# Filling the padding of the q and k DRAM scratch buffers during the layer-1 weight preparation

A Trainium2 kernel in Tile, reviewed for correctness before it was run.

## The reference

~~~python
import numpy as np
import jax
import jax.numpy as jnp
def _softmax(x, axis=-1):
    return jax.nn.softmax(x, axis=axis)
def _gelu(x):
    return jax.nn.gelu(x, approximate=True)
def _silu(x):
    return jax.nn.silu(x)
def _sigmoid(x):
    return jax.nn.sigmoid(x)
def _layernorm(x, axis=-1, eps=1e-05):
    m = jnp.mean(x, axis=axis, keepdims=True)
    v = jnp.var(x, axis=axis, keepdims=True)
    return (x - m) / jnp.sqrt(v + eps)
def _scatter_add(tgt, idx, src, axis=0):
    return tgt.at[idx].add(src)
def _segment_sum(src, seg, n):
    return jax.ops.segment_sum(src, seg, n)
kernel_name = 'mk_seq_postln_d2_jaxref_r4_2f2ebc'
def setup_inputs(seed: int=0):
    np.random.seed(seed)
    _w = jnp.asarray
    def _L0_attn_setup():
        import jax, jax.numpy as jnp
        import numpy as np
        B, T, C, NH = (8, 256, 256, 16)
        HD = C // NH
        EPS = 1e-05
        def _decay_mask(nh, t, dtype):
            gamma = 1.0 - 2.0 ** (-5.0 - jnp.arange(nh, dtype=jnp.float32))
            idx = jnp.arange(t)
            diff = idx[:, None] - idx[None, :]
            mask = diff >= 0
            pow_ = gamma[:, None, None] ** jnp.where(mask, diff, 0).astype(jnp.float32)
            return (jnp.where(mask[None], pow_, 0.0).astype(dtype), gamma.astype(dtype))
        def _reference_tuple_inner(x, past_kv, W_qkv, gn_weight, gn_bias):
            b, t, c = x.shape
            nh = gn_weight.shape[0]
            hd = c // nh
            qkv = x @ W_qkv
            q, k, v = jnp.split(qkv, 3, axis=2)
            split_heads = lambda u: u.reshape(b, t, nh, hd).transpose(0, 2, 1, 3)
            q, k, v = (split_heads(q), split_heads(k), split_heads(v))
            decay, gamma = _decay_mask(nh, t, x.dtype)
            ret = jnp.einsum('bhtd,bhsd->bhts', q, k) * decay
            inner = jnp.einsum('bhts,bhsd->bhtd', ret, v)
            inner_decay = float(nh * hd)
            cross = jnp.einsum('bhtd,hde->bhte', q, past_kv) * inner_decay
            r = inner + cross
            current_kv = gamma[:, None, None] * past_kv + jnp.einsum('bhtd,bhte->bhde', k, v)
            current_kv = current_kv.mean(axis=0)
            y = r.transpose(0, 1, 3, 2)
            mu = y.mean(axis=(1, 2, 3), keepdims=True)
            var = y.var(axis=(1, 2, 3), keepdims=True)
            yn = (y - mu) * jax.lax.rsqrt(var + EPS)
            yn = yn * gn_weight[None, :, None, None] + gn_bias[None, :, None, None]
            out = yn.transpose(0, 3, 1, 2).reshape(b, t, c)
            return (out, current_kv)
        key = jax.random.key(seed)
        k1, k2, k3 = jax.random.split(key, 3)
        x = jax.random.normal(k1, (B, T, C), dtype=jnp.float32)
        past_kv = jax.random.normal(k2, (NH, HD, HD), dtype=jnp.float32) * 0.1
        W_qkv = jax.random.normal(k3, (C, 3 * C), dtype=jnp.float32) * 0.02
        gn_weight = jnp.ones((NH,), dtype=jnp.float32)
        gn_bias = jnp.zeros((NH,), dtype=jnp.float32)
        return {'x': x, 'past_kv': past_kv, 'W_qkv': W_qkv, 'gn_weight': gn_weight, 'gn_bias': gn_bias}
    _L0_attn_in = _L0_attn_setup()
    def _L0_ffn_setup():
        import jax, jax.numpy as jnp
        import numpy as np
        EPS = 1e-06
        LN_EPS = 1e-05
        def _absmean_core(W):
            gamma = jnp.mean(jnp.abs(W)) + EPS
            Ws = W / gamma
            Wq = jnp.sign(Ws) * jnp.minimum(jnp.round(jnp.abs(Ws)), 1.0)
            return (Wq, gamma)
        @jax.custom_vjp
        def absmean(W):
            return _absmean_core(W)[0]
        def _absmean_fwd(W):
            Wq, gamma = _absmean_core(W)
            return (Wq, gamma)
        def _absmean_bwd(gamma, g):
            return (g / gamma,)
        absmean.defvjp(_absmean_fwd, _absmean_bwd)
        def layernorm(x, w, b, eps=LN_EPS):
            mu = jnp.mean(x, axis=-1, keepdims=True)
            var = jnp.mean((x - mu) ** 2, axis=-1, keepdims=True)
            return (x - mu) * jax.lax.rsqrt(var + eps) * w + b
        key = jax.random.key(seed)
        k1, k2, k3 = jax.random.split(key, 3)
        d, h = (256, 1024)
        B, T = (8, 512)
        return {'x': jax.random.normal(k1, (B, T, d), jnp.float32), 'W_fc': jax.random.normal(k2, (h, d), jnp.float32), 'ln_w': jnp.ones((h,), jnp.float32), 'ln_b': jnp.zeros((h,), jnp.float32), 'W_proj': jax.random.normal(k3, (d, h), jnp.float32)}
    _L0_ffn_in = _L0_ffn_setup()
    def _L1_attn_setup():
        import jax, jax.numpy as jnp
        import numpy as np
        EPS = float(np.finfo(np.float32).eps)
        B, S, F_, E, H = (8, 1024, 256, 256, 16)
        HD = E // H
        LAYER = 1
        LAMBDA_INIT = 0.8 - 0.6 * float(np.exp(-0.3 * (LAYER - 1)))
        SCALE = 1.0 / float(np.sqrt(E // 2))
        def _rms(x, g):
            return x * jax.lax.rsqrt(jnp.mean(x * x, axis=-1, keepdims=True) + EPS) * g
        key = jax.random.key(seed)
        ks = jax.random.split(key, 7)
        x = jax.random.normal(ks[0], (B, S, F_), jnp.float32)
        s = 0.02
        Wq = jax.random.normal(ks[1], (E, F_), jnp.float32) * s
        Wk = jax.random.normal(ks[2], (E, F_), jnp.float32) * s
        Wv = jax.random.normal(ks[3], (E, F_), jnp.float32) * s
        W1 = jax.random.normal(ks[4], (E, E), jnp.float32) * s
        W2 = jax.random.normal(ks[5], (E, E), jnp.float32) * s
        lambda_params = jnp.full((4,), 0.8, jnp.float32)
        g1 = jnp.ones((F_,), jnp.float32)
        g2 = jnp.ones((HD,), jnp.float32)
        g3 = jnp.ones((E,), jnp.float32)
        return dict(x=x, Wq=Wq, Wk=Wk, Wv=Wv, lambda_params=lambda_params, g1=g1, g2=g2, g3=g3, W1=W1, W2=W2)
    _L1_attn_in = _L1_attn_setup()
    def _L1_ffn_setup():
        import jax, jax.numpy as jnp
        import numpy as np
        NUM_GROUPS = 2
        EXPERT_CAPACITY = 160
        NUM_SELECTED = 2
        key = jax.random.key(seed)
        k1, k2, k3, k4 = jax.random.split(key, 4)
        B, S, H, E, F = (4, 512, 256, 8, 1024)
        return {'input_emb': jax.random.normal(k1, (B, S, H), dtype=jnp.float32), 'w_router': jax.random.normal(k2, (H, E), dtype=jnp.float32) * 0.02, 'wi': jax.random.normal(k3, (E, H, F), dtype=jnp.float32) * 0.02, 'wo': jax.random.normal(k4, (E, F, H), dtype=jnp.float32) * 0.02}
    _L1_ffn_in = _L1_ffn_setup()
    _d = {'L0_attn_x': _L0_attn_in['x'], 'L0_attn_past_kv': _L0_attn_in['past_kv'], 'L0_attn_W_qkv': _L0_attn_in['W_qkv'], 'L0_attn_gn_weight': _L0_attn_in['gn_weight'], 'L0_attn_gn_bias': _L0_attn_in['gn_bias'], 'L0_ffn_W_fc': _L0_ffn_in['W_fc'], 'L0_ffn_ln_w': _L0_ffn_in['ln_w'], 'L0_ffn_ln_b': _L0_ffn_in['ln_b'], 'L0_ffn_W_proj': _L0_ffn_in['W_proj'], 'L1_attn_Wq': _L1_attn_in['Wq'], 'L1_attn_Wk': _L1_attn_in['Wk'], 'L1_attn_Wv': _L1_attn_in['Wv'], 'L1_attn_lambda_params': _L1_attn_in['lambda_params'], 'L1_attn_g1': _L1_attn_in['g1'], 'L1_attn_g2': _L1_attn_in['g2'], 'L1_attn_g3': _L1_attn_in['g3'], 'L1_attn_W1': _L1_attn_in['W1'], 'L1_attn_W2': _L1_attn_in['W2'], 'L1_ffn_w_router': _L1_ffn_in['w_router'], 'L1_ffn_wi': _L1_ffn_in['wi'], 'L1_ffn_wo': _L1_ffn_in['wo']}
    _x0 = _d['L0_attn_x']
    _d['L0_attn_x'] = jax.random.normal(jax.random.fold_in(jax.random.key(seed), 1), (8, 512, 256), dtype=_x0.dtype)
    del _x0
    return _d
def reference(L0_attn_x, L0_attn_past_kv, L0_attn_W_qkv, L0_attn_gn_weight, L0_attn_gn_bias, L0_ffn_W_fc, L0_ffn_ln_w, L0_ffn_ln_b, L0_ffn_W_proj, L1_attn_Wq, L1_attn_Wk, L1_attn_Wv, L1_attn_lambda_params, L1_attn_g1, L1_attn_g2, L1_attn_g3, L1_attn_W1, L1_attn_W2, L1_ffn_w_router, L1_ffn_wi, L1_ffn_wo):
    def _L0_attn_ref(x, past_kv, W_qkv, gn_weight, gn_bias):
        import jax, jax.numpy as jnp
        import numpy as np
        B, T, C, NH = (8, 256, 256, 16)
        HD = C // NH
        EPS = 1e-05
        def _decay_mask(nh, t, dtype):
            gamma = 1.0 - 2.0 ** (-5.0 - jnp.arange(nh, dtype=jnp.float32))
            idx = jnp.arange(t)
            diff = idx[:, None] - idx[None, :]
            mask = diff >= 0
            pow_ = gamma[:, None, None] ** jnp.where(mask, diff, 0).astype(jnp.float32)
            return (jnp.where(mask[None], pow_, 0.0).astype(dtype), gamma.astype(dtype))
        def _reference_tuple_inner(x, past_kv, W_qkv, gn_weight, gn_bias):
            b, t, c = x.shape
            nh = gn_weight.shape[0]
            hd = c // nh
            qkv = x @ W_qkv
            q, k, v = jnp.split(qkv, 3, axis=2)
            split_heads = lambda u: u.reshape(b, t, nh, hd).transpose(0, 2, 1, 3)
            q, k, v = (split_heads(q), split_heads(k), split_heads(v))
            decay, gamma = _decay_mask(nh, t, x.dtype)
            ret = jnp.einsum('bhtd,bhsd->bhts', q, k) * decay
            inner = jnp.einsum('bhts,bhsd->bhtd', ret, v)
            inner_decay = float(nh * hd)
            cross = jnp.einsum('bhtd,hde->bhte', q, past_kv) * inner_decay
            r = inner + cross
            current_kv = gamma[:, None, None] * past_kv + jnp.einsum('bhtd,bhte->bhde', k, v)
            current_kv = current_kv.mean(axis=0)
            y = r.transpose(0, 1, 3, 2)
            mu = y.mean(axis=(1, 2, 3), keepdims=True)
            var = y.var(axis=(1, 2, 3), keepdims=True)
            yn = (y - mu) * jax.lax.rsqrt(var + EPS)
            yn = yn * gn_weight[None, :, None, None] + gn_bias[None, :, None, None]
            out = yn.transpose(0, 3, 1, 2).reshape(b, t, c)
            return (out, current_kv)
        return _reference_tuple_inner(x, past_kv, W_qkv, gn_weight, gn_bias)[0]
    def _L0_ffn_ref(x, W_fc, ln_w, ln_b, W_proj):
        import jax, jax.numpy as jnp
        import numpy as np
        EPS = 1e-06
        LN_EPS = 1e-05
        def _absmean_core(W):
            gamma = jnp.mean(jnp.abs(W)) + EPS
            Ws = W / gamma
            Wq = jnp.sign(Ws) * jnp.minimum(jnp.round(jnp.abs(Ws)), 1.0)
            return (Wq, gamma)
        @jax.custom_vjp
        def absmean(W):
            return _absmean_core(W)[0]
        def _absmean_fwd(W):
            Wq, gamma = _absmean_core(W)
            return (Wq, gamma)
        def _absmean_bwd(gamma, g):
            return (g / gamma,)
        absmean.defvjp(_absmean_fwd, _absmean_bwd)
        def layernorm(x, w, b, eps=LN_EPS):
            mu = jnp.mean(x, axis=-1, keepdims=True)
            var = jnp.mean((x - mu) ** 2, axis=-1, keepdims=True)
            return (x - mu) * jax.lax.rsqrt(var + eps) * w + b
        h = jnp.einsum('btd,hd->bth', x, absmean(W_fc))
        h = jax.nn.gelu(h, approximate=False)
        h = layernorm(h, ln_w, ln_b)
        return jnp.einsum('bth,dh->btd', h, absmean(W_proj))
    def _L1_attn_ref(x, Wq, Wk, Wv, lambda_params, g1, g2, g3, W1, W2):
        import jax, jax.numpy as jnp
        import numpy as np
        EPS = float(np.finfo(np.float32).eps)
        B, S, F_, E, H = (8, 1024, 256, 256, 16)
        HD = E // H
        LAYER = 1
        LAMBDA_INIT = 0.8 - 0.6 * float(np.exp(-0.3 * (LAYER - 1)))
        SCALE = 1.0 / float(np.sqrt(E // 2))
        def _rms(x, g):
            return x * jax.lax.rsqrt(jnp.mean(x * x, axis=-1, keepdims=True) + EPS) * g
        b, s_len, _ = x.shape
        xn = _rms(x, g1)
        Q = jnp.einsum('bsf,ef->bse', xn, Wq).reshape(b, s_len, H, HD)
        K = jnp.einsum('bsf,ef->bse', xn, Wk).reshape(b, s_len, H, HD)
        V = jnp.einsum('bsf,ef->bse', xn, Wv).reshape(b, s_len, H, HD)
        pQ = jax.nn.elu(Q)
        pK = jax.nn.elu(K)
        Q1, Q2 = jnp.split(pQ, 2, axis=-1)
        K1, K2 = jnp.split(pK, 2, axis=-1)
        kv1 = jnp.einsum('bshe,bshd->bsed', K1, V) * SCALE
        kv2 = jnp.einsum('bshe,bshd->bsed', K2, V) * SCALE
        w1 = jnp.einsum('bshe,bsed->bshd', Q1, kv1)
        w2 = jnp.einsum('bshe,bsed->bshd', Q2, kv2)
        lmb = jnp.exp(lambda_params[0] * lambda_params[1]) - jnp.exp(lambda_params[2] * lambda_params[3]) + LAMBDA_INIT
        attn = w1 - lmb * w2
        attn = (1.0 - LAMBDA_INIT) * _rms(attn, g2)
        attn = attn.reshape(b, s_len, E)
        attn = _rms(attn, g3) + attn
        h = jax.nn.gelu(jnp.einsum('bse,fe->bsf', attn, W1), approximate=False)
        out = jnp.einsum('bsf,ef->bse', h, W2) + attn
        return out
    def _L1_ffn_ref(input_emb, w_router, wi, wo):
        import jax, jax.numpy as jnp
        import numpy as np
        NUM_GROUPS = 2
        EXPERT_CAPACITY = 160
        NUM_SELECTED = 2
        B, S, H = input_emb.shape
        E = w_router.shape[1]
        G = NUM_GROUPS
        T = B * S // G
        C = EXPERT_CAPACITY
        K = NUM_SELECTED
        x = input_emb.reshape(G, T, H)
        router_logits = jnp.einsum('gth,he->gte', x.astype(jnp.float32), w_router.astype(jnp.float32))
        router_probs = jax.nn.softmax(router_logits, axis=-1)
        gate, idx = jax.lax.top_k(router_probs, K)
        mask = jax.nn.one_hot(idx, E, dtype=jnp.float32)
        mask_kt = jnp.swapaxes(mask, 1, 2).reshape(G, K * T, E)
        pos = jnp.cumsum(mask_kt, axis=1) * mask_kt - 1.0
        pos = jnp.swapaxes(pos.reshape(G, K, T, E), 1, 2)
        disp_k = jax.nn.one_hot(pos, C, dtype=jnp.float32) * mask[..., None]
        dispatch = disp_k.sum(axis=2)
        combine = jnp.einsum('gtk,gtkec->gtec', gate, disp_k)
        expert_in = jnp.einsum('gtec,gth->egch', dispatch, x)
        h = jax.nn.relu(jnp.einsum('egch,ehf->egcf', expert_in, wi))
        expert_out = jnp.einsum('egcf,efh->egch', h, wo)
        y = jnp.einsum('gtec,egch->gth', combine, expert_out)
        return y.reshape(B, S, H)
    x = L0_attn_x
    x = _layernorm(x + _L0_attn_ref(x, L0_attn_past_kv, L0_attn_W_qkv, L0_attn_gn_weight, L0_attn_gn_bias), axis=-1)
    x = _layernorm(x + _L0_ffn_ref(x, L0_ffn_W_fc, L0_ffn_ln_w, L0_ffn_ln_b, L0_ffn_W_proj), axis=-1)
    x = _layernorm(x + _L1_attn_ref(x, L1_attn_Wq, L1_attn_Wk, L1_attn_Wv, L1_attn_lambda_params, L1_attn_g1, L1_attn_g2, L1_attn_g3, L1_attn_W1, L1_attn_W2), axis=-1)
    x = _layernorm(x + _L1_ffn_ref(x, L1_ffn_w_router, L1_ffn_wi, L1_ffn_wo), axis=-1)
    return x
_drawn_inputs = setup_inputs
def setup_inputs(seed=0):
    import zlib
    import numpy as np
    out = dict(_drawn_inputs(seed))
    spreads = {'L0_attn_gn_weight': (1.0, 0.2),
     'L0_attn_gn_bias': (0.0, 0.1),
     'L0_ffn_ln_w': (1.0, 0.2),
     'L0_ffn_ln_b': (0.0, 0.1),
     'L1_attn_lambda_params': (0.800000011920929, 0.2),
     'L1_attn_g1': (1.0, 0.2),
     'L1_attn_g2': (1.0, 0.2),
     'L1_attn_g3': (1.0, 0.2)}
    factors = {'L1_ffn_w_router': 2.679, 'L1_ffn_wi': 3.062}
    for name, (base, spread) in spreads.items():
        noise = np.random.default_rng([zlib.crc32(name.encode()), seed]).standard_normal(out[name].shape)
        drawn = base * np.exp(spread * noise) if base else spread * noise
        out[name] = jnp.asarray(drawn.astype(out[name].dtype))
    for name, factor in factors.items():
        out[name] = (out[name] * factor).astype(out[name].dtype)
    return out
~~~

## The kernel before

This version produced NaN or inf:

~~~text
NonfiniteError: k_d0_74 has 32768 nan elements, 50%
~~~

Parts that the change does not touch are left out, as marked.

~~~python
import bisect
import heapq
from contextlib import ExitStack
import numpy as np
import concourse.bass as bass
import concourse.tile as tile
from concourse import mybir
from concourse._compat import with_exitstack
F32 = mybir.dt.float32
F32R = mybir.dt.float32r
I32 = mybir.dt.int32
AF = mybir.ActivationFunctionType
ALU = mybir.AluOpType
AX = mybir.AxisListType
PSUM = bass.MemoryType.PSUM
DRAM = bass.MemoryType.DRAM
P = 128
B, S, D = 8, 512, 256
NC = S // P
NK = D // P
H, HD = 16, 16
FF = 1024
NF = FF // P
E = 8
G = 2
NT = B * S // P
CAP = 160
TT = NT // G
TG = TT * P
NE2 = E // 2
NSLOT = NE2 * 3 * P
NJ = NSLOT // P
COLS = [P, P, 2 * CAP - 2 * P]
LN_EPS = 1e-5
RMS_EPS = float(np.finfo(np.float32).eps)
LAMBDA_INIT = 0.8 - 0.6 * float(np.exp(-0.3 * 0))
QK_SCALE = 1.0 / float(np.sqrt(D // 2))
PAST_SCALE = float(H * HD)
KEY_MIN = -87.33654
def _constants():
# ... lines 41 to 46 left out
    tabs = {
# ... lines 48 to 58 left out
        "iotam": np.tile(np.arange(E) - E, (P, 1)),
        "base": np.tile((begin + P - 1) / P, (P, 1)),
        "limit": np.tile(begin + P - 1 + CAP, (P, 1)),
        "foursel": (i[:, None] % 32 == np.arange(2 * NJ)[None, :]),
        "iota": np.tile(i, (P, 1)),
# ... lines 64 to 73 left out
def tile_layers(ctx: ExitStack, tc: tile.TileContext, ins, out, at):
    nc = tc.nc
    x_d = ins["L0_attn_x"]
    cpool = ctx.enter_context(tc.tile_pool(name="const", bufs=1))
    dram = ctx.enter_context(tc.tile_pool(name="dram", bufs=1, space=DRAM))
    psum = ctx.enter_context(tc.tile_pool(name="psum", bufs=2, space=PSUM))
# ... lines 80 to 82 left out
    first = cpool.tile([P, P], F32, name="cst_ident")
    nc.sync.dma_start(out=first, in_=ins["constants"][:, at["ident"][0] : at["ident"][1]])
    n_const = max(b for _, b in at.values())
    cst = cpool.tile([P, n_const - P], F32, name="cst")
# ... lines 87 to 99 left out
    mhalf = cpool.tile([P, 1], F32, name="mhalf")
    nc.vector.memset(mhalf, -0.5)
    x3_d = [dram.tile([TG + P, D], F32, name=f"x3_d{g}") for g in range(G)]
    y_d = [dram.tile([TG + P, D], F32, name=f"y_d{g}") for g in range(G)]
    q_d = [dram.tile([2 * D, S], F32, name=f"q_d{i}") for i in range(2)]
    k_d = [dram.tile([2 * D, S], F32, name=f"k_d{i}") for i in range(2)]
    v_d = [dram.tile([P, S * D // P], F32, name=f"v_d{i}") for i in range(2)]
# ... lines 107 to 109 left out
    ACT, DVE, POOL, SP, GELU, EXP, DVS, POOLD = range(8)
    TABLE = 1.3
    OVERLAP = {ACT: 0.1, DVE: 0.08, POOL: 0.03, SP: 0.0}
    HOP, HOP_PE = 0.05, 0.2
    PE_OUT = 0.141
    HELD = 1e9
    LAND = 1.9
    V, A, GP, T = nc.vector, nc.scalar, nc.gpsimd, nc.tensor
    M4, AQ = 4, 10
    NVZ, XH = 2, 2
    HH = 2
    SCM = 8
    XB, TB, EX, B8 = 4, 3, 5, 2
    EW = 3
# ... lines 124 to 154 left out
    def slot_tile(pool, tag, shape, name, dtype=F32):
        t, i = claimed(tag)
        new = pool.tile(shape, dtype, tag=f"{tag}_{i}", bufs=1, name=name)
        Plan.slot_of[id(new)] = new, tag, i, t
        return new
    def give(held, t):
        _, tag, i, _ = Plan.slot_of.pop(id(held))
        Plan.free[tag].append((t, i))
    def op(engine, cost, t, fn, *args, use=None, drop=None, bank=None, **kw):
        if engine in (GELU, EXP):
            cost += 0.0 if engine == Plan.loaded else TABLE
            engine, Plan.loaded = ACT, engine
        users = [engine]
# ... lines 168 to 171 left out
        if use is not None:
            t = max(t, Plan.slot_of[id(use)][3] + HOP)
        length = max(cost - OVERLAP[engine], 0.05)
        found = False
        while not found:
# ... lines 177 to 188 left out
        heapq.heappush(Plan.events, (t, Plan.count, lambda: fn(*args, **kw)))
        t += cost
        if drop is not None:
            give(drop, t)
# ... lines 193 to 195 left out
    def flush(t):
        Plan.flushed = max(t, Plan.flushed)
        while Plan.events and Plan.events[0][0] < t:
            heapq.heappop(Plan.events)[2]()
    def pe(cost):
        start = max(Plan.now, Plan.t)
        if start - Plan.now > 1.5:
            Plan.slow = start + (1.5 if start - Plan.now < 3.0 else 8.0)
        cost += min(max(Plan.slow - start, 0.0) / 2, cost)
        Plan.now = Plan.t = start + cost
        return Plan.now + PE_OUT
    def bank(name):
        i = Plan.banks.index(min(Plan.banks))
        assert Plan.banks[i] < HELD, name
        ps = psum.tile([P, 512], F32, tag=f"bank{i}", bufs=1, name=name)
# ... lines 211 to 298 left out
    def rsqrt_wide(pool, dst, src, scale, eps):
        shape = list(dst.shape)
        v = pool.tile(shape, F32, tag="nw_v", name="nw_v")
        t = pool.tile(shape, F32, tag="nw_t", name="nw_t")
# ... lines 303 to 306 left out
        for _ in range(3):
            nc.vector.tensor_tensor(t, dst, dst, ALU.mult)
            nc.vector.scalar_tensor_tensor(t, t, -0.5, v, ALU.mult, ALU.mult)
            nc.vector.scalar_tensor_tensor(dst, t, 1.5, dst, ALU.add, ALU.mult)
    def transposed(dst, src, t, view=lambda ps: ps, cost=0.44, copy=0.59):
        done = 0.0
        for k in range(NK):
            yield from need(t)
            ps = bank("tp")
            for c in range(NC):
                T.transpose(ps[:, c * P : (c + 1) * P], src[:, c, k * P : (k + 1) * P], ident)
            e = op(ACT, copy, pe(cost), A.copy, dst[:, k], view(ps), bank=ps)
            done = max(done, e)
        return done
# ... lines 321 to 353 left out
    NJK = 2 * TT
    chosen = {}
    def choose(b, pool):
        g, t0 = divmod(b * NC, TT)
        if t0 == 0:
            table = pool.tile([P, E * (1 + NJK) + NJK], F32, tag="chosen", bufs=G, name=f"chosen_{g}")
            M = table[:, : E * (1 + NJK)].rearrange("p (e j) -> p e j", e=E)
# ... lines 361 to 375 left out
        def choice(k):
            j0 = 1 + k * TT + t0
            Mk = M[:, :, j0 : j0 + NC].rearrange("p e t -> p t e")
            nc.vector.tensor_reduce(one, tmp, AX.X, ALU.min)
# ... lines 380 to 389 left out
        def gate_of(k):
            j0 = 1 + k * TT + t0
            Mk = M[:, :, j0 : j0 + NC].rearrange("p e t -> p t e")
            nc.vector.tensor_tensor(tmp, Mk, ex, ALU.mult)
# ... lines 394 to 404 left out
    def route(g, pool):
# ... lines 406 to 408 left out
        N = E * NJK
# ... lines 410 to 486 left out
        gates[g] = cpool.tile([P, NJ], F32, name=f"sgate_{g}")
        srcs[g] = cpool.tile([P, NJ], I32, name=f"srci_{g}")
# ... lines 489 to 503 left out
    with ExitStack() as stages:
        ET = mybir.EngineType
# ... lines 506 to 508 left out
        wts = stages.enter_context(tc.tile_pool(name="wts", bufs=1))
        wk = stages.enter_context(tc.tile_pool(name="wk", bufs=1))
        ffn_stack, ret_stack = ExitStack(), ExitStack()
        fb = ffn_stack.enter_context(tc.tile_pool(name="fb", bufs=1, side="right"))
        ab = ret_stack.enter_context(tc.tile_pool(name="ab", bufs=1))
        wqkv = ab.tile([P, NK, 3 * D], F32, name="wqkv")
        xhs = {}
        HT = S // 2
        def dma(t, out, in_, cost=0.4):
            return op(SP, cost, t, nc.sync.dma_start, out=out, in_=in_) + LAND
        def rows_x(b):
            return x_d[b].rearrange("(c p) d -> p c d", p=P)
        def fetch_half(i):
            b, half = divmod(i, 2)
            xhs[i] = slot_tile(ab, "xh", [P, NC // 2, D], f"xh_{i}")
            return dma(Plan.t, xhs[i], rows_x(b)[:, 2 * half : 2 * half + 2], cost=1.2)
        fetch_half(0)
        dma(0.0, wqkv, ins["L0_attn_W_qkv"].rearrange("(k p) n -> p k n", p=P))
        dma(0.0, cst, ins["constants"][:, P:n_const])
        past = ab.tile([P, 2, HD], F32, name="past")
        dma(0.0, past, ins["L0_attn_past_kv"].rearrange("(m h) d e -> (h d) m e", m=2))
        gn = ab.tile([P, 2, H], F32, name="gn")
        states = [ab.tile([P, 2, 2, 64], F32, name=f"state_{i}") for i in range(2)]
        gnp = ab.tile([P, 2, 2], F32, name="gnp")
        gnt = ab.tile([P, 2, H], F32, name="gnt")
        vzs = [ab.tile([P, 2, H // 2, 48], F32, name=f"vz_{i}") for i in range(NVZ)]
# ... lines 535 to 543 left out
                            blockg[rows, m, :].rearrange("p (h e) -> p h e", e=HD), 0.0,
                            bc(past[rows, m, :], 1, 4), ALU.is_gt, ALU.mult,
                        )
                    nc.vector.tensor_scalar(
                        state[rows, :, half, :], state[rows, :, half, :], PAST_SCALE, None, ALU.mult
                    )
        def prepare_gn():
            for j in range(2):
                nc.vector.tensor_tensor(gnt, bc(gn[:, j, :], 1, 2), headsel, ALU.mult)
                nc.vector.tensor_reduce(gnp[:, j, :], gnt, AX.X, ALU.add)
        op(DVS, 2.0, 10.5, prepare_past)
        op(DVS, 0.85, 40.0, prepare_gn)
        fcT = fb.tile([P, NK, FF], F32R, name="fcT")
        prT = fb.tile([P, NF, D + 2], F32R, name="prT")
        prbias = fb.tile([P, D], F32, name="prbias")
        prsum = fb.tile([P, D], F32, name="prsum")
        lnf = fb.tile([P, 3, NF], F32, name="lnf")
        lnwb = fb.tile([P, 2, NF], F32, name="lnwb")
        def threshold(name, parts, ts):
            tot = fb.tile([P, len(parts)], F32, name=f"{name}_t")
            for i, (part, t) in enumerate(zip(parts, ts)):
                t = op(
                    DVE, 0.61, t, V.tensor_reduce, tot[:, i : i + 1], part, AX.X, ALU.add,
                    apply_absolute_value=True,
                )
            yield from need(t)
            ps = bank(f"{name}_ps")
            for i in range(len(parts)):
                T.matmul(
                    ps[:, 0:1], ones, tot[:, i : i + 1], start=(i == 0), stop=(i == len(parts) - 1)
                )
            half = fb.tile([P, 2], F32, name=f"{name}_h")
            def halves():
                nc.vector.tensor_scalar(
                    half[:, 1:2], ps[:, 0:1], 1.0 / (FF * D), 1e-6, ALU.mult, ALU.add
                )
                nc.vector.tensor_scalar(half[:, 0:1], half[:, 1:2], 0.5, None, ALU.mult)
                nc.vector.tensor_scalar(half[:, 1:2], half[:, 1:2], -0.5, None, ALU.mult)
            return half, op(DVE, 0.5, pe(0.5), halves, bank=ps)
        def ternary(qs, ws, half, t):
            ends = []
            for q, w in zip(qs, ws):
                e = op(DVS, 0.36, t, V.tensor_scalar, q, w, half[:, 1:2], None, ALU.is_lt)
                ends.append(op(
                    DVS, 0.64, e, V.scalar_tensor_tensor, q, w, half[:, 0:1], q, ALU.is_gt,
                    ALU.subtract,
                ))
            return ends
        def prepare_ffn():
            big = fb.tile([P, 2, FF * D // P], F32, tag="big", bufs=1, name="prepare")
            w_fc, q_fc = (big[:, i].rearrange("p (n c) -> p n c", n=NF) for i in range(2))
            w_pr, q_pr = (
                slot_tile(wk, "b8", [P, NK, FF], f"pr_{i}") for i in "wq"
            )
            fc_rows = ins["L0_ffn_W_fc"].rearrange("(n p) c -> p n c", p=P)
            pr_rows = ins["L0_ffn_W_proj"].rearrange("(m p) c -> p m c", p=P)
            fours = range(4)
            for i in fours:
                dma(0.0, w_fc[:, 2 * i : 2 * i + 2], fc_rows[:, 2 * i : 2 * i + 2])
            def half_row(x, i):
                return x[:, i // 2, i % 2 * 512 : (i % 2 + 1) * 512]
            for i in fours:
                dma(0.0, half_row(w_pr, i), half_row(pr_rows, i))
            def vectors():
                for j, k in enumerate(("L0_ffn_ln_w", "L0_ffn_ln_b")):
                    with nc.allow_non_contiguous_dma(reason="a vector of 1024, once"):
                        nc.sync.dma_start(
                            out=lnwb[:, j, :], in_=ins[k].rearrange("(n p) -> p n", p=P)
                        )
            op(SP, 0.0, 0.0, vectors)
            def factors():
                w, (two, rest, inv) = lnwb[:, 0, :], (lnf[:, i, :] for i in range(3))
                nc.vector.tensor_scalar(
                    two.bitcast(I32), w.bitcast(I32), 0x7F800000, None, ALU.bitwise_and
                )
                nc.vector.tensor_scalar(two, two, 2.0**126, None, ALU.min)
                nc.vector.tensor_scalar(
                    inv.bitcast(I32), two.bitcast(I32), -1.0, float(254 << 23), ALU.mult, ALU.add
                )
                nc.vector.tensor_tensor(rest, w, inv, ALU.mult)
                nc.vector.tensor_scalar(inv, two, 0.0, None, ALU.is_equal)
                nc.vector.tensor_tensor(rest, rest, inv, ALU.add)
                nc.vector.reciprocal(inv, rest)
                nc.vector.tensor_scalar(inv, inv, -1.0 / FF, None, ALU.mult)
                nc.vector.tensor_copy(prT[:, :, D], inv)
                nc.vector.tensor_tensor(prT[:, :, D + 1], inv, prT[:, :, D].bitcast(F32), ALU.subtract)
            op(DVS, 1.8, 26.0, factors)
            for j, k in enumerate(("L0_attn_gn_weight", "L0_attn_gn_bias")):
                dma(0.0, gn[:, j, :], ins[k].partition_broadcast(P))
            parts = [[big[:, k, i * 512 : (i + 1) * 512] for i in fours] for k in range(2)]
            half, t = yield from threshold("fc", parts[0], [12.5, 13.5, 14.7, 16.2])
            ready = ternary(parts[1], parts[0], half, t)
            parts = [[half_row(w, i) for i in fours] for w in (w_pr, q_pr)]
            half, t = yield from threshold("pr", parts[0], [18.5, 19.5, 20.5, 21.5])
            ready_pr = max(ternary(parts[1], parts[0], half, t))
            for n4 in range(NF // 4):
                for k in range(NK):
                    yield from need(ready[2 * n4 + 1])
                    ps = bank("fc_tp")
                    for n in range(4):
                        T.transpose(
                            ps[:, n * P : (n + 1) * P],
                            q_fc[:, n4 * 4 + n, k * P : (k + 1) * P], ident,
                        )
                    fc_done = op(
                        ACT, 0.6, pe(0.46), A.copy, fcT[:, k, n4 * 512 : (n4 + 1) * 512], ps, bank=ps
                    )
            raw = big[:, 0].rearrange("p (f d) -> p f d", f=NF)
            for n2 in range(NF // 2):
                yield from need(ready_pr)
                ps = bank("pr_tp")
                for n in range(2):
                    for m in range(NK):
                        T.transpose(
                            ps[:, (n * 2 + m) * P : (n * 2 + m + 1) * P],
                            q_pr[:, m, (n2 * 2 + n) * P : (n2 * 2 + n + 1) * P], ident,
                        )
                t = op(
                    ACT, 0.6, pe(0.46), A.copy,
                    raw[:, n2 * 2 : n2 * 2 + 2, :].rearrange("p n d -> p (n d)"), ps, bank=ps,
                )
            give(w_pr, Plan.now)
            give(q_pr, Plan.now)
            for f in range(0, NF, 2):
                w = op(
                    DVS, 0.62, t, V.tensor_tensor, prT[:, f : f + 2, :D], raw[:, f : f + 2],
                    bc(lnf[:, 0, f : f + 2], 2, D), ALU.mult,
                )
            yield from need(t)
            for j, (to, name) in enumerate(((prsum, "pr_sum"), (prbias, "pr_bias"))):
                acc = bank(name)
                for f in range(NF):
                    T.matmul(
                        acc[:, :D], lnwb[:, j, f : f + 1].to_broadcast([P, P]), raw[:, f, :],
                        start=(f == 0), stop=(f == NF - 1),
                    )
                e = op(ACT, 0.4, pe(3.5), A.copy, to, acc[:, :D], bank=acc)
                yield from need(0.0)
            t = max(w, e)
            yield later(t)
            return t
        l1w = ("L1_attn_Wq", "L1_attn_Wk", "L1_attn_Wv", "L1_attn_W1", "L1_attn_W2")
        l1T = wts.tile([P, NK, len(l1w), D], F32, name="l1T")
        g1 = wts.tile([P, NK], F32, name="g1")
        g2b = wts.tile([P, D], F32, name="g2b")
        g3b = wts.tile([P, D], F32, name="g3b")
        lamv = wts.tile([P, 1], F32, name="lamv")
        router = wts.tile([P, NK, 32], F32, name="router")
        lamq = wts.tile([P, 1], F32, name="lamq")
        vts = [wts.tile([P, 16 * NC * HD + HD], F32, name=f"vt_{i}") for i in range(2)]
        def prepare_l1():
            for i in range(2):
                op(POOL, 0.1, Plan.t, GP.memset, vts[i][:, 16 * NC * HD :], 0.0)
            zrow = slot_tile(wk, "ex", [P, D], "zrow")
            t = op(DVE, 0.2, Plan.t, V.memset, zrow, 0.0, use=zrow)
            for g in range(G):
                dma(t, x3_d[g][TG : TG + P, :], zrow)
                dma(t, y_d[g][TG : TG + P, :], zrow)
            give(zrow, t + 4.0)
            t0 = Plan.t
            def vector():
                with nc.allow_non_contiguous_dma(reason="a vector of 256, once"):
                    nc.sync.dma_start(out=g1, in_=ins["L1_attn_g1"].rearrange("(n p) -> p n", p=P))
            op(SP, 0.0, t0, vector)
            dma(t0, g3b, ins["L1_attn_g3"].partition_broadcast(P))
            g2 = wts.tile([P, HD], F32, name="g2")
            dma(t0, g2, ins["L1_attn_g2"].partition_broadcast(P))
            lp = wts.tile([P, 4], F32, name="lp")
            dma(t0, lp, ins["L1_attn_lambda_params"].partition_broadcast(P))
            le = wts.tile([P, 2], F32, name="le")
            lv = lp.rearrange("p (a b) -> p a b", b=2)
            t = op(POOL, 0.3, t0, GP.memset, router, 0.0)
            dma(
                t, router[:, :, :E], ins["L1_ffn_w_router"].rearrange("(k p) e -> p k e", p=P)
            )
            ready = t0 + 9.0
            op(
                DVE, 0.4, ready, V.tensor_scalar, g2b.rearrange("p (h d) -> p h d", d=HD),
                bc(g2, 1, H), 1.0 - LAMBDA_INIT, None, ALU.mult,
            )
            t = op(DVE, 0.2, ready, V.tensor_tensor, le, lv[:, :, 0], lv[:, :, 1], ALU.mult)
            t = op(EXP, 0.2, t, A.activation, le, le, AF.Exp)
            def lam():
                nc.vector.tensor_tensor(lamv, le[:, 1:2], le[:, 0:1], ALU.subtract)
                nc.vector.tensor_scalar(lamv, lamv, LAMBDA_INIT, None, ALU.subtract)
                nc.vector.scalar_tensor_tensor(
                    lamq, second[:, 0:1], lamv, second[:, 1:2], ALU.mult, ALU.add
                )
            op(DVE, 0.4, t, lam)
            for i, k in enumerate(l1w):
                if i:
                    yield from hold("m4")
                w = slot_tile(wk, "m4", [P, NK, D], f"l1w_{i}")
                dma(Plan.t, w, ins[k].rearrange("(m p) c -> p m c", p=P))
                yield from need(max(Plan.t + 6.0, ready))
                ps = bank("l1_tp")
                for kk in range(NK):
                    for m in range(NK):
                        T.transpose(
                            ps[:, (kk * NK + m) * P : (kk * NK + m + 1) * P],
                            w[:, m, kk * P : (kk + 1) * P], ident,
                        )
                t = pe(0.46)
                give(w, t)
                for kk in range(NK):
                    to, got = l1T[:, kk, i, :], ps[:, kk * D : (kk + 1) * D]
                    if i < 2:
                        to = to.rearrange("p (m d h) -> p m h d", m=2, d=HD)
                        got = got.rearrange("p (m h d) -> p m h d", m=2, d=HD)
                    last = ps if kk == NK - 1 else None
                    if i < 3:
                        e = op(
                            ACT, 0.45, t, A.activation, to, got, AF.Copy, scale=g1[:, kk : kk + 1],
                            bank=last,
                        )
                    else:
                        e = op(ACT, 0.4, t, A.copy, to, got, bank=last)
            yield later(e)
            return e
        rTs, x1s, zs, x2s, aps = {}, {}, {}, {}, {}
        def load_x(i):
            t = Plan.t + (4.0 if i == 0 else 22.0 if i < 4 else 5.0)
            if i > 0:
                t = max(t, fetch_half(i))
            yield later(t)
            return t
        def chunks(ap):
            return ap.rearrange("p (c t) -> p c t", t=P)
        def masked(name, ps, mask, t):
            got, done = [], t
            for i in range(4):
                sm = slot_tile(wk, "scm", [P, 4, P], f"{name}_{i}")
                src = ps[i].rearrange("p (h t) -> p h t", h=4)
                if i == 0:
                    e = op(ACT, 0.59, t, A.copy, sm, src, use=sm, bank=ps[i])
                    e = op(POOL, 1.3, e, GP.tensor_tensor, sm, sm, bc(mask, 1, 4), ALU.mult)
                else:
                    e = op(
                        DVE, 0.68, t, V.tensor_tensor, sm, src, bc(mask, 1, 4), ALU.mult, use=sm,
                        bank=ps[i],
                    )
                got.append(sm)
                done = max(done, e)
            return got, done
        halves = {}
        def stage_a0(i):
            xh = xhs.pop(i)
            yield from need(0.0)
            ps = bank("tp")
            for k in range(NK):
                for c in range(2):
                    T.transpose(
                        ps[:, k * HT + c * P : k * HT + (c + 1) * P], xh[:, c, k * P : (k + 1) * P],
                        ident,
                    )
            xT = slot_tile(wk, "T", [P, NK, HT], f"xT_{i}")
            turned = op(
                ACT, 0.59, pe(0.5), A.copy, xT, ps.rearrange("p (k t) -> p k t", k=NK), bank=ps
            )
            give(xh, Plan.now)
            q, qd, kT, qb = (
                slot_tile(ab, "aq", [P, 2, HT], f"{n}_{i}") for n in ("q", "qd", "kT", "qb")
            )
            at_vz = claimed("vz")[1]
            vz = vzs[at_vz]
            Plan.slot_of[i, "vz"] = vz, "vz", at_vz, 0.0
            def spread_table(table):
                return bc(table, 2, 2)
            def split_chunks(ap):
                return ap.rearrange("p m (c t) -> p m c t", t=P)
            for which in range(2):
                yield from need(turned)
                ps = bank("qk_ps")
                for m in range(2):
                    for k in range(NK):
                        T.matmul(
                            ps[:, m * HT : (m + 1) * HT],
                            wqkv[:, k, which * D + m * P : which * D + (m + 1) * P],
                            xT[:, k, :], start=(k == 0), stop=(k == NK - 1),
                        )
                pv = ps.rearrange("p (m t) -> p m t", m=2)
                t = pe(1.73)
                if which == 0:
                    e = op(ACT, 0.59, t, A.copy, q, pv, bank=ps)
                    qe = op(
                        POOL, 1.28, e, GP.tensor_tensor, split_chunks(qd), split_chunks(q),
                        spread_table(qdec), ALU.mult,
                    )
                    lower, upper = slice(64), slice(64, P)
                    kept = dma(e, qb[upper], q[upper], cost=0.5)
                    qs = max(kept, dma(max(qe, kept - LAND), q[upper], qd[lower], cost=0.5))
                    qs = max(qs, dma(qe, qb[lower], qd[upper], cost=0.5))
                else:
                    ke = op(
                        DVE, 0.68, t, V.tensor_tensor, split_chunks(kT), split_chunks(pv),
                        spread_table(qinv), ALU.mult, bank=ps,
                    )
            yield from need(turned)
            ps = bank("v_ps")
            for c in range(2):
                for k in range(NK):
                    T.matmul(
                        ps[:, c * D : (c + 1) * D], xT[:, k, c * P : (c + 1) * P],
                        wqkv[:, k, 2 * D : 3 * D], start=(k == 0), stop=(k == NK - 1),
                    )
            ve = op(
                ACT, 0.6, pe(1.73), A.copy,
                vz.rearrange("p c g (j e) -> p (c g) j e", e=HD)[:, :, 0::2, :],
                ps.rearrange("p (g j e) -> p g j e", j=2, e=HD), bank=ps,
            )
            give(xT, Plan.now)
            halves[i] = q, qd, kT, vz, qb, qs, qe, max(qe, ke), ve
            yield later(max(qe, ke, ve))
            return max(qe, ke, ve)
        def stage_a1(b):
            kd, qz = {}, {}
            def ready(half):
                while 2 * b + half not in halves:
                    yield later(Plan.t + 0.3)
                return halves[2 * b + half]
            def pad_q(c, t):
# ... lines 865 to 872 left out
            st = wk.tile([P, NC, 6], F32, tag="gn_st", bufs=4, name=f"gn_st_{b}")
# ... lines 874 to 876 left out
            def scores(c, t):
# ... lines 878 to 896 left out
                if c < NC - 1:
                    kd[c] = ab.tile([P, D], F32, tag="kd", bufs=2, name=f"kd_{b}_{c}")
# ... lines 899 to 904 left out
            for c in range(NC):
# ... lines 906 to 964 left out
                if c < NC - 1:
# ... lines 966 to 974 left out
                    else:
                        fresh = ab.tile([P, 2, 64], F32, tag="fresh", bufs=2, name=f"fresh_{b}_{c}")
# ... lines 977 to 999 left out
        def stage_a2(b):
            rT, st, ready = rTs.pop(b)
            yield from hold("x")
            x_sb = slot_tile(wk, "x", [P, NC, D], f"x_{b}")
            landed = dma(Plan.t, x_sb, rows_x(b), cost=2.4) + 0.5
            mv = wk.tile([P, 2], F32, tag="gn_mv", name=f"gn_mv_{b}")
            gs = wk.tile([P, 3], F32, tag="gn_s", name=f"gn_s_{b}")
# ... lines 1007 to 1024 left out
            ga = wk.tile([P, 2, 2], F32, tag="gn_a", name=f"gn_a_{b}")
# ... lines 1026 to 1066 left out
        def stage_b(b):
            x1 = x1s.pop(b)
            st = wk.tile([P, 3, NC], F32, tag="f_st", bufs=2, name=f"f_st_{b}")
            ends = []
            for half in range(2):
# ... lines 1072 to 1091 left out
                hs = fb.tile([P, 2, NF, HT], F32R, tag="big", bufs=1, name=f"fT_{b}_{half}")
                sq = fb.tile([P, HT], F32, tag="fsq", bufs=1, name=f"fsq_{b}_{half}")
# ... lines 1094 to 1186 left out
        def stage_bn(b):
# ... lines 1188 to 1190 left out
            rs1 = wk.tile([P, NC], F32, tag="rms1", bufs=2, name=f"rms1_{b}")
# ... lines 1192 to 1201 left out
        def stage_c1(b):
# ... lines 1203 to 1215 left out
            for which in (1, 0):
                for m in range(NK):
# ... lines 1218 to 1236 left out
                    if which == 0:
                        to = q_d[b % 2].rearrange("y n -> (y n)").rearrange(
                            "(m x p u) -> m p x u", m=2, x=16, u=32
                        )
                        t = dma(t, to[m, :P], qk.rearrange("p (x u) -> p x u", u=32), cost=2.0)
                    else:
                        to = k_d[b % 2].rearrange("y n -> (y n)").rearrange(
                            "(a m x p u) -> a m p x u", a=2, m=2, x=16, u=16
                        )
                        got = qk.rearrange("p (x a u) -> a p x u", a=2, u=16)
                        t = max(dma(t, to[a, m, :P], got[a], cost=2.0) for a in range(2))
                    give(qk, t)
                    ends.append(t)
# ... lines 1250 to 1264 left out
            v = x2n.rearrange("p c d -> p (c d)").rearrange("p (h n) -> p h n", h=H)
            to = v_d[b % 2].rearrange("(h t) (q n) -> t q h n", t=8, q=16)
            e = max(dma(t, to[i], v[i::8], cost=0.62) for i in range(8))
            ends.append(e)
            give(x2n, e)
# ... lines 1270 to 1273 left out
        def stage_hd(b):
# ... lines 1275 to 1277 left out
            Plan.slot_of[b, "vt"] = vt, "vt", at_vt, 0.0
            kT = k_d[b % 2].rearrange("y n -> (y n)").rearrange("(w c y n) -> c y w n", w=4, y=P, n=P)
            qT = q_d[b % 2].rearrange("y n -> (y n)").rearrange("(m c y n) -> c y m n", m=2, y=P, n=D)
            for c in range(NC):
                if c > 0:
                    yield from hold_later("hh")
                hh = slot_tile(wk, "hh", [P, 4 * D], f"hh_{b}_{c}")
                t = dma(Plan.t, hh[:, : 2 * D].rearrange("p (w n) -> p w n", w=4), kT[c], cost=0.9)
                t = max(
                    t, dma(Plan.t, hh[:, 2 * D :].rearrange("p (m n) -> p m n", m=2), qT[c], cost=0.8)
                )
                heads[b].append((hh, t))
                if c == 0:
                    vts_of[b] = vt, dma(t - LAND, vt[:, : 16 * NC * HD], v_d[b % 2], cost=1.5)
            yield later(Plan.t)
            return Plan.t
# ... lines 1294 to 1352 left out
        def stage_c2(b):
            x2 = x2s.pop(b)[0]
            ap, t0 = aps.pop(b)
            ah = ap.rearrange("p c h z -> p (c h) z")[:, :, :HD]
            t = slot_tile(wk, "m4", [P, NC, D], f"t_{b}")
            tv = t.rearrange("p c (h d) -> p (c h) d", d=HD)
            hs = wk.tile([P, NC * H], F32, tag="hs", name=f"hs_{b}")
            ss = wk.tile([P, NC * H], F32, tag="hss", name=f"hss_{b}")
            e = op(ACT, 1.06, t0, A.activation, tv, ah, AF.Square)
            e = op(DVE, 1.22, e, V.tensor_reduce, ss, tv, AX.X, ALU.add)
            e = op(DVS, 2.85, e, rsqrt_wide, wk, hs, ss, 1.0 / HD, RMS_EPS)
# ... lines 1364 to 1369 left out
            rs = wk.tile([P, NC], F32, tag="rms3_ss", name="rms3_ss")
# ... lines 1371 to 1416 left out
            e = max(layernorm(wk, xo, a, ts, on_act=True))
            kept = dma(e, rows_of(x3_d, b), xo, cost=2.4)
            kept = max(kept, dma(e, rows_of(y_d, b), xo, cost=2.4))
            yield later(e)
            yield from hold("T")
# ... lines 1422 to 1440 left out
            logits[b] = wk.tile([P, NC, E], F32, tag="logits", bufs=B, name=f"logits_{b}")
# ... lines 1442 to 1450 left out
        def open_experts(k):
            (ret_stack, ffn_stack)[k].close()
            pools[k] = stages.enter_context(
                tc.tile_pool(name=f"mo{k}", bufs=1, side=("left", "right")[k], reuse_waits="tile")
# ... lines 1455 to 1460 left out
        def load_expert(i):
# ... lines 1462 to 1466 left out
            elif i in spare_w:
                wi = slot_tile(wk, "b8", [P, NK, FF], f"wi_{i}")
                wo = slot_tile(wk, "b8", [P, NF, D], f"wo_{i}")
                landed = dma(t, wi, ins["L1_ffn_wi"][e].rearrange("(k p) f -> p k f", p=P), cost=5.0)
                weights[i] = wi, wo, None
                t = max(
                    landed,
                    dma(t, wo, ins["L1_ffn_wo"][e].rearrange("(f p) d -> p f d", p=P), cost=5.0),
                )
            else:
                k = claimed("w")[1]
                pool = pools[0 if k < 2 else 1]
                wi = pool.tile([P, NK, FF], F32, tag=f"wi{k}", bufs=1, name=f"wi_{i}")
                landed = dma(t, wi, ins["L1_ffn_wi"][e].rearrange("(k p) f -> p k f", p=P), cost=5.0)
                wo = pool.tile([P, NF, D], F32, tag=f"wo{k}", bufs=1, name=f"wo_{i}")
                weights[i] = wi, wo, k
                t = max(
                    landed,
                    dma(t, wo, ins["L1_ffn_wo"][e].rearrange("(f p) d -> p f d", p=P), cost=5.0),
                )
            yield later(t)
# ... lines 1488 to 1621 left out
        def meet():
            g = G - 1
            token = pools[0].tile([P, 3], F32, tag="tail_token", name="tail_token")
            row = pools[0].tile([P, 3], I32, tag="tail_row", name="tail_row")
# ... lines 1626 to 1675 left out
        def finish_last():
            y, (_, row) = tail["y"], tail["same"]
            written = []
            between = pools[0].tile([P, 1], F32, tag="tail_gap", name="tail_gap")
            rows = out.rearrange("b s d -> (b s) d")
            st = pools[0].tile([P, 3, 6], F32, tag="tail_st", name="tail_st")
            mv = pools[0].tile([P, 3, 2], F32, tag="tail_mv", name="tail_mv")
            rs = pools[0].tile([P, 3], F32, tag="tail_rs", name="tail_rs")
# ... lines 1684 to 1690 left out
            def put(j, n):
# ... lines 1692 to 1696 left out
                for store in stored:
                    tc.add_manual_dep(
                        w.ins, store.ins.name,
                        mybir.DependencyInfo(
                            mybir.DependencyClass.Sync, mybir.DependencyReason.DATA
# ... lines 1702 to 1704 left out
                for other in written:
                    tc.declare_no_dep(w.ins, other.ins, reason="the same bytes")
                written.append(w)
            ready = []
# ... lines 1709 to 1729 left out
        def finish(b):
            g = b * G // B
            z = slot_tile(wk, "x", [P, NC, D], f"z_{b}")
            t = Plan.t
            landing = dma(t, z, rows_of(y_d, b), cost=2.4)
            landing = max(landing, t + (9.0 if g == 0 else 4.0 + 2.9 * (b - B // G)))
            yield later(landing)
# ... lines 1737 to 1851 left out
_INS = [
# ... lines 1853 to 1858 left out
def kernel(**inputs):
    import concourse.bacc as bacc
    from concourse.bass_utils import run_bass_kernel_spmd
    nc = bacc.Bacc("TRN2", target_bir_lowering=False, num_devices=1)
    constants, at = _constants()
    arrays, ins = {}, {}
    for name, a in [(n, inputs[n]) for n in _INS] + [("constants", constants)]:
        a = np.ascontiguousarray(a)
        arrays[f"in_{name}"] = a
        ins[name] = nc.dram_tensor(
            f"in_{name}", a.shape, mybir.dt.from_np(a.dtype), kind="ExternalInput"
        ).ap()
    out = nc.dram_tensor("out_0", (B, S, D), F32, kind="ExternalOutput").ap()
    with tile.TileContext(nc) as tc:
        tile_layers(tc, ins, out, at)
    r = run_bass_kernel_spmd(nc, [arrays], core_ids=[0])
    return r.results[0]["out_0"]
~~~

## The change

The layer-1 attention stage stores q and k in DRAM scratch in a padded layout. One DMA can then load all 128 partitions, with each group of 16 useful rows starting on a 32-partition boundary. Half of each scratch buffer is padding that no stage writes, so the whole-buffer reads in `stage_hd` pick up unwritten memory. The change adds four DMAs in `prepare_l1` that copy finite numbers from the constants table into that padding, once for each of the two q and two k buffers, long before the first read.

~~~diff
--- before.py
+++ after.py
@@ -700,8 +700,12 @@
                 dma(t, x3_d[g][TG : TG + P, :], zrow)
                 dma(t, y_d[g][TG : TG + P, :], zrow)
             give(zrow, t + 4.0)
             t0 = Plan.t
+            filler = ins["constants"].rearrange("p n -> (p n)")[: S * D]
+            for to, n in ((q_d[0], 32), (k_d[0], 64), (q_d[1], 32), (k_d[1], 64)):
+                to = to.rearrange("y n -> (y n)").rearrange("(x w n) -> w x n", x=n, w=2)
+                dma(t0, to[1], filler.rearrange("(x n) -> x n", x=n), cost=3.0)
             def vector():
                 with nc.allow_non_contiguous_dma(reason="a vector of 256, once"):
                     nc.sync.dma_start(out=g1, in_=ins["L1_attn_g1"].rearrange("(n p) -> p n", p=P))
             op(SP, 0.0, t0, vector)
~~~

## The check

The check is the build for the chip, then a run in the instruction-level simulator with its race detector on. The run must end, and the outputs must be finite and agree with the reference within bounds. The ways it can end:

A. it passes
B. a data race: two accesses to the same memory (SBUF, PSUM or DRAM) that nothing orders, a PSUM bank conflict among them
C. a semaphore race: a wait that different increments can meet, or an increment or clear that is not ordered with a wait and can change what the wait sees
D. deadlock or hang: instructions wait on each other for ever, whether the build finds the cycle, the simulator stops, or the run times out
E. NaN or inf turns up in an output or on the way
F. wrong values: finite, but they differ from the reference by more than the check allows
G. a read of memory that was never written or still holds another tile's data, or an access out of bounds
H. the build refuses the kernel: no space, an operand or instruction that the hardware rules do not allow, or a check of the builder such as low-precision accumulation
I. the chip stops the program with an error

## The review, before the run

**Coverage of the padding (safe).**
- k is stored through `"(a m x p u) -> a m p x u"` with a=2, m=2, x=16, u=16, so p=256 and only `:P` is written. That is 64 blocks of 4096 elements with the upper 2048 unwritten.
- The filler view `"(x w n) -> w x n"` with x=64, w=2 gives n=2048, and `to[1]` is exactly those upper halves.
- For q, u=32 gives 32 blocks of 8192. With x=32, n=4096 and `to[1]` again matches.
- The earlier report, 32768 NaN or 50%, fits one `kT[c]` read of 4·128·128 = 65536 elements.

**Source.** `filler` needs 131072 elements, so `constants` must be at least 1024 columns wide. Most of the table list is hidden. The visible uses (`ident`, `qdec`, `qinv`, `iota`, `blockg`, `headsel` and the masks) suggest more than that. The dtype appears to be F32 on both sides and the values finite.

**Use of the padding.** Data lands in partitions 32·(x%4)+d with d<16, and padding in rows 16–31 of each quadrant. A 16-row contraction starting at 0/32/64/96 never touches it. The consuming matmuls are hidden; a 32-row contraction would give wrong values.

**Ordering on q_d and k_d.** Filler and data writes touch disjoint elements. The `stage_hd` reads are traced much later and overlap the filler, so they get a tracked dependency. No race is apparent. The DMA shapes (32×16 KiB and 64×8 KiB rows) are ordinary.

**Planner order inside `prepare_l1` (least trusted).** Instructions are not traced where `op` is called. They are pushed as `heapq.heappush(Plan.events, (t, Plan.count, ...))` and traced in order of planned start. Dependencies follow that trace order, so a consumer planned before its producer reads an unwritten tile.

- Each filler has `cost=3.0`. `OVERLAP[SP]` is 0.0, so each takes a full 3.0 of SP time, 12.0 in total, booked from `t0`.
- The four `zrow` DMAs are booked ahead of them, at 0.4 each just after a 0.2 memset. On a free SP the fillers run from about t0+1.8 to t0+13.8.
- `g1` has length 0.05 and may slip into the small gap at the front.
- `g3b`, `g2`, `lp`, `router` and the first `l1w_0` load need 0.4 each. They are booked after the fillers, so `g2` starts near t0+14.2, `lp` near t0+14.6 and `l1w_0` near t0+15.4.
- The times returned for `g2` and `lp` are discarded. Their consumers use the fixed `ready = t0 + 9.0`. The `g2b` `tensor_scalar` reads `g2` at about t0+9.0 and the `le` multiply reads `lp` at about t0+9.4, both ahead of their DMAs.
- `l1w_0` has the same defect. `need(max(Plan.t + 6.0, ready))` releases the transposes at about t0+9, while the load event is still unflushed.

Before the change these small DMAs finished around t0+4 to t0+6, so 9.0 was enough. Escape needs SP already fragmented into gaps shorter than 3.0, yet with about 2 µs free in 0.4 pieces before t0+9. That is possible, since part of `op` and the main loop are hidden, but unlikely with SP lightly loaded in the layer-0 stages.

If the order flips, `g2` and `lp` are fresh `wts` memory, which reads as NaN. A complaint about a read with no earlier write, or a slot deadlock, is the alternative form.

**Other SP users (safe).** `load_x`, `stage_a0`, `stage_a2` and `stage_hd` all wait on the time `dma` returns, so a 12 µs shift only delays them. `router` and `g3b` are consumed much later.

**PSUM and semaphores.** The change touches no bank, and the framework generates all semaphores.

Chances: A 0.30, B 0.02, C 0.01, D 0.07, E 0.33, F 0.04, G 0.15, H 0.07, I 0.01.

Forecast: E

## The result

The version read memory that it had not written, or went out of bounds.

~~~text
RuntimeError: Attempt to read data for sbuf tensor g2_535 (id: 79) accessed memory that's uninitialized
~~~

## The repair

A later version passed the same check. Against the failing version:

~~~diff
--- before.py
+++ after.py
@@ -695,57 +695,57 @@
             for i in range(2):
                 op(POOL, 0.1, Plan.t, GP.memset, vts[i][:, 16 * NC * HD :], 0.0)
             zrow = slot_tile(wk, "ex", [P, D], "zrow")
             t = op(DVE, 0.2, Plan.t, V.memset, zrow, 0.0, use=zrow)
             for g in range(G):
                 dma(t, x3_d[g][TG : TG + P, :], zrow)
                 dma(t, y_d[g][TG : TG + P, :], zrow)
             give(zrow, t + 4.0)
             t0 = Plan.t
-            filler = ins["constants"].rearrange("p n -> (p n)")[: S * D]
-            for to, n in ((q_d[0], 32), (k_d[0], 64), (q_d[1], 32), (k_d[1], 64)):
-                to = to.rearrange("y n -> (y n)").rearrange("(x w n) -> w x n", x=n, w=2)
-                dma(t0, to[1], filler.rearrange("(x n) -> x n", x=n), cost=3.0)
             def vector():
                 with nc.allow_non_contiguous_dma(reason="a vector of 256, once"):
                     nc.sync.dma_start(out=g1, in_=ins["L1_attn_g1"].rearrange("(n p) -> p n", p=P))
             op(SP, 0.0, t0, vector)
-            dma(t0, g3b, ins["L1_attn_g3"].partition_broadcast(P))
+            ready = dma(t0, g3b, ins["L1_attn_g3"].partition_broadcast(P))
             g2 = wts.tile([P, HD], F32, name="g2")
-            dma(t0, g2, ins["L1_attn_g2"].partition_broadcast(P))
+            ready = max(ready, dma(t0, g2, ins["L1_attn_g2"].partition_broadcast(P)))
             lp = wts.tile([P, 4], F32, name="lp")
-            dma(t0, lp, ins["L1_attn_lambda_params"].partition_broadcast(P))
+            ready = max(ready, dma(t0, lp, ins["L1_attn_lambda_params"].partition_broadcast(P)))
             le = wts.tile([P, 2], F32, name="le")
             lv = lp.rearrange("p (a b) -> p a b", b=2)
             t = op(POOL, 0.3, t0, GP.memset, router, 0.0)
             dma(
                 t, router[:, :, :E], ins["L1_ffn_w_router"].rearrange("(k p) e -> p k e", p=P)
             )
-            ready = t0 + 9.0
+            ready = max(ready, t0 + 9.0)
+            filler = ins["constants"].rearrange("p n -> (p n)")[: S * D]
+            for to, n in ((q_d[0], 32), (k_d[0], 64), (q_d[1], 32), (k_d[1], 64)):
+                to = to.rearrange("y n -> (y n)").rearrange("(x w n) -> w x n", x=n, w=2)
+                dma(ready, to[1], filler.rearrange("(x n) -> x n", x=n), cost=3.0)
             op(
                 DVE, 0.4, ready, V.tensor_scalar, g2b.rearrange("p (h d) -> p h d", d=HD),
                 bc(g2, 1, H), 1.0 - LAMBDA_INIT, None, ALU.mult,
             )
             t = op(DVE, 0.2, ready, V.tensor_tensor, le, lv[:, :, 0], lv[:, :, 1], ALU.mult)
             t = op(EXP, 0.2, t, A.activation, le, le, AF.Exp)
             def lam():
                 nc.vector.tensor_tensor(lamv, le[:, 1:2], le[:, 0:1], ALU.subtract)
                 nc.vector.tensor_scalar(lamv, lamv, LAMBDA_INIT, None, ALU.subtract)
                 nc.vector.scalar_tensor_tensor(
                     lamq, second[:, 0:1], lamv, second[:, 1:2], ALU.mult, ALU.add
                 )
             op(DVE, 0.4, t, lam)
             for i, k in enumerate(l1w):
                 if i:
                     yield from hold("m4")
                 w = slot_tile(wk, "m4", [P, NK, D], f"l1w_{i}")
-                dma(Plan.t, w, ins[k].rearrange("(m p) c -> p m c", p=P))
-                yield from need(max(Plan.t + 6.0, ready))
+                landed = dma(Plan.t, w, ins[k].rearrange("(m p) c -> p m c", p=P), cost=1.3)
+                yield from need(max(landed, Plan.t + 6.0, ready))
                 ps = bank("l1_tp")
                 for kk in range(NK):
                     for m in range(NK):
                         T.transpose(
                             ps[:, (kk * NK + m) * P : (kk * NK + m + 1) * P],
                             w[:, m, kk * P : (kk + 1) * P], ident,
                         )
                 t = pe(0.46)
                 give(w, t)
~~~

## Which parts matter

Each of these was run through the same check:

- only the part of the repair at lines 704 to 707 (from `filler = ins["constants"].rearrange("p n -> (p n)")[: S * D]`) of the failing version: produced NaN or inf ("NonfiniteError: k_d0_74 has 32768 nan elements, 50%")
- only the part of the repair at lines 712 to 716 (from `dma(t0, g3b, ins["L1_attn_g3"].partition_broadcast(P))`) of the failing version: read memory that it had not written, or went out of bounds, as before
- only the part of the repair at lines 741 to 742 (from `dma(Plan.t, w, ins[k].rearrange("(m p) c -> p m c", p=P))`) of the failing version: read memory that it had not written, or went out of bounds, as before
- the repair without its part at lines 704 to 707 (from `filler = ins["constants"].rearrange("p n -> (p n)")[: S * D]`) of the failing version: passed the check
- the repair without its part at lines 723 to 723 (from `ready = t0 + 9.0`) of the failing version: produced NaN or inf ("NonfiniteError: k_d0_74 has 32768 nan elements, 50%")
- the repair without its part at lines 741 to 742 (from `dma(Plan.t, w, ins[k].rearrange("(m p) c -> p m c", p=P))`) of the failing version: produced NaN or inf ("NonfiniteError: l1_tp_728 has 32768 nan elements, 100%")

## Why

**The fault.** `op` does not trace an instruction when it is called. It books a time on the engine and pushes a closure with `heapq.heappush(Plan.events, (t, Plan.count, lambda: fn(*args, **kw)))`. `flush` then runs the closures in order of planned time. Planned time therefore decides trace order, and a dependency can only be drawn to a write that was traced earlier.

The change books four filler DMAs from `t0` with `dma(t0, to[1], ..., cost=3.0)`, ahead of the small loads that stand below them in the code. `OVERLAP` for SP is 0.0, so the four fillers take 12.0 of planned queue time.

If SP is otherwise free, the four `zrow` stores at 0.4 each end near t0+1.8 and the fillers run to about t0+13.8. `g3b` is then booked there and `g2` near t0+14.2. These figures are an estimate, because part of `op` is left out.

The reader of `g2` does not wait for that time. `dma(t0, g2, ...)` discards its return value, and the `tensor_scalar` on `bc(g2, 1, H)` is planned at `ready = t0 + 9.0`. It is traced before the DMA that fills `g2`, and the tool stops on `g2_535`.

Without the fillers the same loads land near t0+5, inside the fixed 9.0. The constant had only held while the queue was lightly booked.

**What the runs show.**
- With only the fillers removed (lines 704 to 707), the `g2` complaint disappears and the old NaN in `k_d0_74` returns. The fillers' bookings caused this failure, and the fillers are also needed.
- With only lines 712 to 716, the failure stays. `ready` collects the landing times, but the surviving `ready = t0 + 9.0` overwrites them.
- With only lines 741 to 742, the failure stays. That part concerns the `l1w` weights and not `g2`.
- The repair without lines 704 to 707 passes. The fillers are still booked at `t0` there (and a second time at `ready`), so moving them is not needed to cure `g2`. In that run the cure is `ready = max(ready, t0 + 9.0)` together with the `ready` values collected from `dma`.
- The repair without line 723 gives the `k_d0_74` NaN. That part also carries the re-added fillers, so without it the padding is unwritten again.
- The repair without lines 741 to 742 gives NaN in `l1_tp_728`, 100% of 32768 elements. 32768 is 128 × 256, the size of one `ps[:, kk * D : (kk + 1) * D]` read. It is the same defect in a second place. The weight load's return value was discarded, and `need(max(Plan.t + 6.0, ready))` let the transposes go ahead of a load that the fillers had pushed back. `max(landed, ...)` closes it.

The repair is a real cure. It makes the planned times of the readers of `g2`, `lp` and the weights follow the times that their own DMAs return, so each of those writes is traced first and a true dependency exists. The relocation of the fillers lets the small loads go early, but it is not needed to pass.

**Not settled.** Fillers only at `t0`, with the waits repaired, were not run. Whether `cost=1.3` matters apart from `landed` is not shown, nor which weight trip produced `l1_tp_728`. The evidence does not say whether the message came while building or simulating. It also does not show why the early read of a weight surfaced as NaN while that of `g2` was refused as uninitialized. `lp` was exposed to the same reordering, but the run stopped at `g2`.

## On a chip

If the program reached a chip, it would do harm: the `g2b` multiply would have no wait on the load of `g2` and would use whatever SBUF held there, so layer 1 would work from wrong numbers, and nothing shown here would make the chip report it. This rests on the trace order that the code fixes and on the overview page of the Trainium skill, which says that engines run in parallel and are ordered only by semaphores; no chip run is shown.

## The review in hindsight

The review named the cause and the line: the fillers booked from `t0`, the discarded return times, `ready = t0 + 9.0`, and `g2` as the first exposed reader. It chose another letter, E at 0.33 against G at 0.15.

The step that went wrong is "`g2` and `lp` are fresh `wts` memory, which reads as NaN". That made NaN the main outcome of a read before any write and left a complaint about such a read as the alternative form. The earlier NaN came from `k_d0_74`, a buffer that was half written. Here the reader is the first instruction traced on `g2`, so no write at all precedes it, which is literally a read of memory never written. An early weight read did surface as NaN in another run. Still, the review's own finding described G more directly.

It also rated A at 0.30 after arithmetic that showed `g2` about 5 late, on the chance that SP was already fragmented. Its remark on `l1w_0` pointed at the mechanism of the second place that the repair had to fix.

## What to carry to other kernels

Where instructions are traced in order of a planned time, check that every reader's time is no earlier than the value that its own producer returned; a fixed allowance such as `t0 + 9.0` does not follow the queue. When work is added to a queue, look for every later booking on that queue whose return value is dropped, and compare the new booked time with the reader's constant. Repair all such readers together: here, with the waits for `g2` and `lp` repaired and the weight loads left as they were, the run failed at the weights.
